# Transformer block with modulated causal attention and a routed mixture of experts

A Trainium2 kernel in raw Bass, and a series of changes to it. Each change is traced through the code, then its result is given.

The kernel runs four batches in a `Fori` loop, each through layer norm, causal attention over 16 heads, an output projection, a second norm, a shared expert and routing; afterwards 64 routed experts each gather 96 rows, transform them and add them into `out`. SP loads and stores, Pool makes constants, issues the indirect DMAs and does a few elementwise ops, the Scalar engine evacuates and activates, the Vector engine does the elementwise work and the Tensor engine the matmuls and transposes. Buffers lie at fixed offsets in SBUF, mostly with two to four slots, and `pA` to `pD` each hold two PSUM banks. All order between engines comes from named semaphores: those in `BATCH_SIGNALS` are cleared by Pool at the end of each batch, and inside a batch the Vector engine orders most dependent ops of its own with `link`, which waits on `vch` right after the op.

## The inputs

The reference program's inputs, by name, type and shape:

~~~text
L0_attn_X: float32 [4, 1024, 512]
L0_attn_Wq: float32 [512, 512]
L0_attn_bq: float32 [512]
L0_attn_Wk: float32 [512, 512]
L0_attn_bk: float32 [512]
L0_attn_Wv: float32 [512, 512]
L0_attn_bv: float32 [512]
L0_attn_Wo: float32 [512, 512]
L0_attn_bo: float32 [512]
L0_ffn_gate_w: float32 [512, 64]
L0_ffn_bias: float32 [64]
L0_ffn_w_gate: float32 [64, 512, 192]
L0_ffn_w_up: float32 [64, 512, 192]
L0_ffn_w_down: float32 [64, 192, 512]
L0_ffn_ws_gate: float32 [512, 192]
L0_ffn_ws_up: float32 [512, 192]
L0_ffn_ws_down: float32 [192, 512]
L0_c: float32 [4, 512]
L0_wmod: float32 [512, 3072]
~~~

## The kernel

This version passes the check below. Parts that the changes do not touch are left out, as marked.

~~~python
from contextlib import ExitStack
import concourse.bass as bass
from concourse import mybir
ALU = mybir.AluOpType
ACT = mybir.ActivationFunctionType
AX_X = mybir.AxisListType.X
F32 = mybir.dt.float32
F32R = mybir.dt.float32r
BF16 = mybir.dt.bfloat16
U32 = mybir.dt.uint32
P = 128
B, S, D = 4, 1024, 512
T = B * S
HEADS, DH = 16, 32
KT = D // P
NT = S // P
CH = 512
NC = S // CH
GH = P // DH
NG = HEADS // GH
E, TOPK, F = 64, 6, 192
FH = F // 2
GROUPS, GSIZE, KGROUPS = 8, 8, 4
CAP = 2 * (2 * 256 * TOPK // E)
ROUNDS = CAP // 8
EPS = 1e-5
QSCALE = float(DH) ** -0.25
ROUTE_SCALE = 2.5
BIG = 1e30
KiB = 1024
STK = 3 * DH + 1
def chunk_steps():
    return [(c, kt, max(0, kt * P - c * CH)) for c in range(NC) for kt in range((c + 1) * CH // P)]
def max_units():
    return [(i, kc, j, min(CH, (i + 1) * P - kc * CH))
            for i in reversed(range(NT)) for kc in range(i * P // CH + 1) for j in range(GH)]
STEPS = chunk_steps()
UNITS = max_units()
NS, NU = len(STEPS), len(UNITS)
DPG = NU + 1
# ... lines 41 to 54 left out
SHARE = share_units()
BATCH_SIGNALS = """xn xt hh hl vp vr qk hi lo dq df negm st ex pv od at op xg var rs h2 tr wk h2h h2l lg th gu tg hs dn pre
    val vt lst vch x0 x1 mod wv wqk qkw0 qkw1 stk0 stk1 stk2 m wo wsd xi0 xi1 hw0 hw1 ww pw0 pw1 gabo""".split()
def build(nc, x, wqkvo, bq, bk, bv, bo, gate_w, bias, w_gu, w_dn, ws_gu, ws_dn, c_t, wmod, out):
    scr_w = nc.dram_tensor("scr_w", [4, 2, P, KT * D], F32, kind="Internal").ap()
    scr_gu = nc.dram_tensor("scr_gu", [2, P, KT * 2 * F], F32, kind="Internal").ap()
    scr_dn = nc.dram_tensor("scr_dn", [2, FH, 2 * D], F32, kind="Internal").ap()
    scr_qk = nc.dram_tensor("scr_qk", [2, 2, D, S], F32, kind="Internal").ap()
    scr_one = nc.dram_tensor("scr_one", [1, GH * S], F32, kind="Internal").ap()
    scr_mod = nc.dram_tensor("scr_mod", [B, 6, D], F32, kind="Internal").ap()
    HW = D + E
    htab = nc.dram_tensor("htab", [T + CAP, HW], F32, kind="Internal").ap()
    ctx = ExitStack()
    with ctx:
        arena = ctx.enter_context(nc.sbuf_tensor("arena", [P, 207 * KiB // 4], F32))
        del arena
        base = nc.sbuf_base - 207 * KiB
        def at(name, off, shape, dt=F32):
            return nc.alloc_sbuf_tensor_at(name, shape, dt, offset=base + off)
        def pair(name):
            return ctx.enter_context(nc.psum_tensor(name, [P, 2, 512], F32))
        sems = {}
        def sem(name):
            sems[name] = ctx.enter_context(nc.semaphore("s_" + name))
            return sems[name]
        pA, pB, pC, pD = (pair(n) for n in ("pA", "pB", "pC", "pD"))
        AB = [pA, pB]
# ... lines 82 to 140 left out
        def rt(name, off, shape, dt=F32):
            return at(name, STK0 + off, shape, dt)
# ... lines 143 to 175 left out
        NW = 4
# ... lines 177 to 182 left out
        hhe = [at(f"hhe{n}", 66 * KiB + 768 * n, [CAP, F]) for n in range(2)]
        hte = [at(f"hte{n}", 68 * KiB + 768 * n, [FH, 2, CAP]) for n in range(2)]
        gbs = [at(f"gbs{n}", 70 * KiB + 2048 * n, [CAP, D]) for n in range(2)]
        ye = [at(f"ye{n}", 74 * KiB + 2048 * n, [CAP, D]) for n in range(2)]
        idc = [at(f"idc{n}", 78 * KiB + 32 * n, [CAP, 1], U32) for n in range(NW)]
        ohc = [at(f"ohc{n}", 79 * KiB + 256 * n, [3 * B, CAP], BF16) for n in range(2)]
# ... lines 189 to 196 left out
        oge = at("oge", 105 * KiB, [E, CAP])
        ohb = [at(f"ohb{n}", 106 * KiB + 256 * n, [E, CAP], BF16) for n in range(B)]
        gbr = at("gbr", 108 * KiB, [B, D])
        gbp = [at(f"gbp{n}", 110 * KiB + 1024 * n, [B, D], BF16) for n in range(3)]
        gbq = [at(f"gbq{n}", 114 * KiB + 2048 * n, [B, D]) for n in range(2)]
        for n in BATCH_SIGNALS:
            sem(n)
        batch_sems = [sems[n] for n in BATCH_SIGNALS]
        for n in ("cst", "cst_v", "ld", "wst0", "wst1", "wsp_h", "wsp_l", "wwr0", "wwr1", "modm", "modc", "modv", "mw",
                  "csil", "zr",
                  "mrg", "mch", "idt", "idx", "ohd", "g12", "pre_idx",
                  "we0", "we1", "we2", "we3", "ga0", "ga1", "ga2", "ga3", "ic", "xte", "gte", "gue", "the", "hhe",
                  "hte", "htc", "dne", "gbm", "gbs", "ye", "sc", "oc", "ech", "fgb", "pas", "end", "go_sp", "go_act", "go_dve", "go_pe"):
            sem(n)
        s = sems
        s_x, s_qkw, s_stk = [s["x0"], s["x1"]], [s["qkw0"], s["qkw1"]], [s["stk0"], s["stk1"], s["stk2"]]
        s_xi, s_hw, s_pw = [s["xi0"], s["xi1"]], [s["hw0"], s["hw1"]], [s["pw0"], s["pw1"]]
        s_we, s_ga = [s[f"we{n}"] for n in range(4)], [s[f"ga{n}"] for n in range(4)]
        s_wst, s_wwr = [s["wst0"], s["wst1"]], [s["wwr0"], s["wwr1"]]
        VCH_PER = 183
        def need(eng, name, it, n, per=None):
            eng.wait_ge(s[name], n)
        def batches(eng, body):
            with eng.Fori(0, B) as it:
                body(it)
        def end_of_batch(eng, name):
            eng.drain().then_inc(s["end"], 1)
            eng.wait_ge(s["go_" + name], 1)
            eng.sem_clear(s["go_" + name])
        splits = [(wqkvo[k], KT * D, P, scr_w[k]) for k in range(4)]
        splits += [(ws_gu, KT * 2 * F, P, scr_gu), (ws_dn, 2 * D, FH, scr_dn)]
        def store_split(sp, k):
            src, n, rows, dst = splits[k]
            sp.wait_ge(s["wsp_l"], k + 1)
            for part, t in ((0, wsh), (1, wsl)):
                sp.dma_start(dst[part], t[k % 2][0:rows, 0:n].bitcast(F32)).then_inc(s_wwr[k % 2], 16)
        def load_expert(sp, e, r, reused):
            src_g = w_gu[bass.ds(e, 1)].rearrange("o p k f -> (o p) k f")
            src_d = w_dn[bass.ds(e, 1)].rearrange("o p k f -> (o p) k f")
            if reused:
                sp.wait_ge(s["dne"], e - (NW - 1))
            sp.dma_start(weg[r][:, :, :], src_g).then_inc(s_we[r], 16)
            sp.dma_start(wed[r][:, :, :], src_d).then_inc(s_we[r], 16)
        def evac_chunk(act, it, g, c):
            need(act, "pv", it, g * NS + (4 if c == 0 else NS))
            n = g * NC + c
            if n >= 1:
                need(act, "at", it, n)
            act.activation(od[:, :, :], pC[:, :, :], ACT.Copy).then_inc(s["od"], 1)
        block = ctx.enter_context(nc.Block())
        @block.sync
        def _(sp):
# ... lines 249 to 272 left out
            def body(it):
# ... lines 274 to 282 left out
                for n, dst in ((0, sa_c), (1, ca_c)):
                    sp.dma_start(dst[:, :], mod[n].rearrange("(k p) -> p k", p=P), allow_slow_non_contiguous=True).then_inc(s["mod"], 16)
                for n, dst in ((2, ga), (4, cb1), (3, sbm), (5, gb)):
                    sp.dma_start(dst[:, :], mod[n].partition_broadcast(P)).then_inc(s["mod"], 16)
# ... lines 287 to 289 left out
                for k, dst in ((0, wq), (1, wk_)):
                    for n in range(2):
                        sp.dma_start(dst[n][:, :, :].bitcast(F32), scr_w[k, n].rearrange("p (k d) -> p k d", k=KT)).then_inc(s["wqk"], 16)
                def load_stack(g):
                    for u in range(2):
                        sp.wait_ge(s_qkw[u], 32 * (2 * g + 2))
                    for dst, t, parts in ((q_stk[g % 3], 0, (0, 1, 0)), (k_stk[g % 3], 1, (0, 0, 1))):
                        for r, part in enumerate(parts):
                            src = scr_qk[t, part, g * P:(g + 1) * P, :].rearrange("(j d) s -> d j s", d=DH)
                            sp.dma_start(dst[r * DH:(r + 1) * DH, :, :].bitcast(F32), src).then_inc(s_stk[g % 3], 16)
                    sp.dma_start(k_stk[g % 3][3 * DH:STK, :, :].rearrange("p j s -> p (j s)").bitcast(F32), scr_one).then_inc(
                        s_stk[g % 3], 16)
                for u in range(16):
# ... lines 303 to 314 left out
                def shift_row(g):
                    need(sp, "df", it, DPG * (g + 1))
                    sp.dma_start(q_stk[g % 3][3 * DH:STK, :, :].rearrange("p j s -> p (j s)").bitcast(F32),
                                 mrow[:, :].bitcast(F32)).then_inc(s["m"], 16)
# ... lines 319 to 331 left out
                def load_x(i):
                    if i >= 2:
                        need(sp, "xg", it, i - 1)
                    sp.dma_start(x_in[:, i % 2, :], xt[i]).then_inc(s_xi[i % 2], 16)
# ... lines 336 to 354 left out
            sp.dma_start(mall[:, B * CAP:2 * B * CAP], lists[E:2 * E, :]).then_inc(s["mrg"], 16)
            sp.dma_start(gbr[:, :], scr_mod[:, 5, :]).then_inc(s["fgb"], 16)
            load_expert_peeled = 3
            for e in range(load_expert_peeled):
                load_expert(sp, e, e, False)
            sp.wait_ge(s["idx"], 1)
            for n in range(3):
                sp.dma_start(gb12[B * n:B * n + B, :], gbp[n][:, :]).then_inc(s["g12"], 16)
                for b in range(B):
                    sp.dma_start(oh[B * n + b:B * n + b + 1, :], ohb[b][:, :]).then_inc(s["g12"], 16)
            load_expert(sp, 3, 3, False)
            with sp.Fori(0, (E - NW) // NW) as k:
                for r in range(NW):
                    load_expert(sp, k * NW + (NW + r), r, True)
        @block.gpsimd
        def _(pool):
# ... lines 371 to 374 left out
            pool.memset(nhalf[:, :], -0.5).then_inc(s["cst_v"], 1)
            pool.memset(ident_b[:, :], 0.0).then_inc(s["cst_v"], 1)
            pool.memset(mask_t[:, :], 0.0).then_inc(s["cst_v"], 1)
            pool.memset(zrow[:, :], 0.0).then_inc(s["zr"], 1)
            pool.memset(onev[:, :], 1.0).then_inc(s["zr"], 1)
            pool.wait_ge(s["cst_v"], 7)
            pool.affine_select(out=ident[:, :], in_=ident[:, :], compare_op=ALU.not_equal, fill=1.0, base=0,
                               pattern=[[-1, P]], channel_multiplier=1).then_inc(s["cst_v"], 1)
            pool.affine_select(out=ident_b[:, :], in_=ident_b[:, :], compare_op=ALU.not_equal, fill=1.0, base=0,
                               pattern=[[-1, P]], channel_multiplier=1).then_inc(s["cst_v"], 1)
            pool.affine_select(out=mask_t[:, :], in_=mask_t[:, :], compare_op=ALU.is_ge, fill=-BIG, base=0,
                               pattern=[[1, P]], channel_multiplier=-1).then_inc(s["cst_v"], 1)
            pool.affine_select(out=mask[:, :], in_=mask[:, :], compare_op=ALU.is_ge, fill=-BIG, base=S - P,
                               pattern=[[-1, S]], channel_multiplier=1).then_inc(s["cst_v"], 1)
            pool.affine_select(out=tri[:, :].rearrange("p (g h) -> p g h", g=GROUPS),
                               in_=tri[:, :].rearrange("p (g h) -> p g h", g=GROUPS), compare_op=ALU.is_ge, fill=0.0,
                               base=-1, pattern=[[1, GROUPS], [-1, GROUPS]], channel_multiplier=0).then_inc(s["cst_v"], 1)
            pool.iota(tokn[:, :], pattern=[[-P, NT]], base=T, channel_multiplier=-1,
                      allow_small_or_imprecise_dtypes=True).then_inc(s["cst_v"], 1)
            pool.iota(slots_f[:, :], pattern=[[1, CAP]], base=0, channel_multiplier=0,
                      allow_small_or_imprecise_dtypes=True).then_inc(s["cst_v"], 1)
            def body(it):
                need(pool, "var", it, NT)
                pool.tensor_tensor(rstd[:, :], var[:, :], nhalf[:, :], ALU.pow).then_inc(s["rs"], 1)
                need(pool, "mod", it, 16 * 7)
                pool.tensor_tensor(gabo[:, :], gabo[:, :], ga[:, :], ALU.mult).then_inc(s["gabo"], 1)
                pool.wait_ge(s["gabo"], 1)
                need(pool, "at", it, NG * NC)
                for i in range(NT):
                    pool.wait_ge(s_xi[i % 2], 16 * (i // 2) + 16)
                    if i >= 2:
                        need(pool, "h2", it, i - 1)
                    pool.tensor_tensor(od[:, i % 2, :], x_in[:, i % 2, :], gabo[:, :], ALU.add).then_inc(s["xg"], 1)
                    need(pool, "var", it, NT + i + 1)
                    pool.tensor_tensor(rstd[:, i:i + 1], var[:, i:i + 1], nhalf[:, i:i + 1], ALU.pow).then_inc(s["rs"], 1)
                pool.drain()
                pool.wait_ge(s["end"], 4)
                for x in batch_sems:
                    pool.sem_clear(x)
                pool.sem_clear(s["end"])
                for n in ("sp", "act", "dve", "pe"):
                    pool.sem_inc(s["go_" + n], 1)
            batches(pool, body)
            def gather(e, r):
                pool.tensor_copy(idc[r][:, :], idu[:, bass.ds(e, 1)]).then_inc(s["ic"], 1)
                pool.wait_ge(s["ic"], e + 1)
                pool.sem_inc(s["pas"], 1)
                pool.indirect_dma_start(gath[r][:, :], None, htab, bass.IndirectOffsetOnAxis(ap=idc[r][:, :], axis=0)).then_inc(
                    s_ga[r], 16)
            def scatter(e, r, first):
                pool.wait_ge(s["ye"], e + 1)
                if not first:
                    pool.wait_ge(s["sc"], e * 16)
                pool.sem_inc(s["pas"], 1)
                pool.indirect_dma_start(out, bass.IndirectOffsetOnAxis(ap=idc[r][:, :], axis=0), ye[r % 2][:, :], None,
                                        compute_op=ALU.add).then_inc(s["sc"], 16)
            pool.wait_ge(s["idt"], 2)
            gather(0, 0)
            gather(1, 1)
            gather(2, 2)
            scatter(0, 0, True)
            gather(3, 3)
            with pool.Fori(0, (E - NW) // NW) as k:
                for r in range(NW):
                    e = k * NW + (r + 1)
                    scatter(e, (r + 1) % NW, False)
                    gather(k * NW + (r + 4), r)
            for e in range(E - NW + 1, E):
                scatter(e, e % NW, False)
            pool.wait_ge(s["sc"], 16 * E)
        @block.scalar
        def _(act):
# ... lines 447 to 453 left out
            for n in range(6):
                act.wait_ge(s["modm"], n + 1)
                act.activation(modr[:, n, :], AB[n // 2 % 2][0:B, n % 2, :], ACT.Copy).then_inc(s["modc"], 1)
            act.wait_ge(s["cst"], 80)
            act.mul(bqs[:, :], bq_c[:, :], QSCALE).then_inc(s["csil"], 1)
# ... lines 459 to 515 left out
            def xcopy(e, r):
                act.wait_ge(s["xte"], e + 1)
                act.activation(gt[r % 2][:, :, :], pB[:, r % 2, 0:KT * CAP].rearrange("p (k q) -> p k q", k=KT),
                               ACT.Copy).then_inc(s["gte"], 1)
            def gbcopy(e, r, early):
                act.wait_ge(s["gbm"], e + 1)
                if not early:
                    act.wait_ge(s["ye"], e - 1)
                act.activation(gbs[r % 2][:, :], pD[0:CAP, 0, :], ACT.Copy).then_inc(s["gbs"], 1)
            def htcopy(e, r, early):
                act.wait_ge(s["hte"], e + 1)
                if not early:
                    act.wait_ge(s["dne"], e - 1)
                act.activation(hte[r % 2][:, :, :], pD[0:FH, 1, 0:2 * CAP].rearrange("p (k q) -> p k q", k=2),
                               ACT.Copy).then_inc(s["htc"], 1)
            def slot(e, r, more, early=False):
                act.wait_ge(s["gue"], e + 1)
                if not early:
                    act.wait_ge(s["hhe"], e - 1)
                act.activation(the[r % 2][:, :], pA[0:CAP, r % 2, 0:F], ACT.Tanh, scale=0.5).then_inc(s["the"], 1)
                if more:
                    xcopy(e + 1, r + 1)
# ... lines 538 to 557 left out
        def _(dve):
# ... lines 559 to 569 left out
            def link(ins):
                chain[0] += 1
                ins.then_inc(s["mch"], 1)
                dve.wait_ge(s["mch"], chain[0])
# ... lines 574 to 585 left out
            def body(it):
                n_ch = [0]
                def link(ins):
                    n_ch[0] += 1
                    ins.then_inc(s["vch"], 1)
                    dve.wait_ge(s["vch"], n_ch[0])
# ... lines 592 to 609 left out
                def qk_low(u):
                    need(dve, "hi", it, u + 1)
                    dve.tensor_tensor(lo_s[:, u % 2, :], wk[:, u % 2, :], hi_s[:, u % 2, :].bitcast(F32),
                                      ALU.subtract).then_inc(s["lo"], 1)
                def unit_max(g, u):
                    i, kc, j, w = UNITS[u]
                    n = g * DPG + u
                    need(dve, "dq", it, n + 1)
                    x0 = kc * CH - i * P + S - P
                    dve.tensor_tensor_reduce(pD[:, n % 2, 0:w], pD[:, n % 2, 0:w], mask[:, x0:x0 + w], 1.0, -3e38, ALU.add,
                                             ALU.max, mx[:, j, i, kc:kc + 1]).then_inc(s["df"], 1)
                def group_max(g):
                    need(dve, "df", it, g * DPG + NU)
                    link(dve.tensor_tensor(mx[:, :, 4:8, 0], mx[:, :, 4:8, 0], mx[:, :, 4:8, 1], ALU.max))
                    dve.tensor_scalar(negm[:, :].rearrange("p (j i) -> p j i", j=GH), mx[:, :, :, 0], -1.0, None,
                                      ALU.mult).then_inc(s["negm"], 1)
                    n = g * DPG + NU
                    need(dve, "dq", it, n + 1)
                    if g:
                        need(dve, "m", it, 16 * g, per=64)
                    dve.tensor_copy(mrow[:, :], pD[0:GH * NT, n % 2, 0:P]).then_inc(s["df"], 1)
                def attn_out(g, c):
                    n = g * NC + c
                    need(dve, "od", it, n + 1)
                    if n:
                        need(dve, "at", it, n)
                    link(dve.transpose(tmp[:, 0, :], od[:, 1, :]))
                    blk = tmp[:, 0, :].rearrange("p (b r) -> p b r", r=32)
                    link(dve.reciprocal(tmp[:, 1, 0:16], blk[:, :, 0]))
                    link(dve.tensor_copy(blk, tmp[:, 1, 0:16].unsqueeze(2).to_broadcast([P, 16, 32])))
                    link(dve.transpose(tmp[:, 1, :], tmp[:, 0, :]))
                    link(dve.tensor_tensor(tmp[:, 0, :], od[:, 0, :], tmp[:, 1, :], ALU.mult))
                    hi = h_hi[:, g, c * CH:(c + 1) * CH]
                    link(dve.tensor_copy(hi, tmp[:, 0, :]))
                    dve.tensor_tensor(h_lo[:, g, c * CH:(c + 1) * CH], tmp[:, 0, :], hi.bitcast(F32),
                                      ALU.subtract).then_inc(s["at"], 1)
                for u in range(8):
                    qk_low(u)
# ... lines 648 to 651 left out
                group_max(0)
                for g in range(NG):
                    at_u = 0
                    for st in range(NS):
                        if g + 1 < NG:
                            for _ in range(SHARE[st]):
                                unit_max(g + 1, at_u)
                                at_u += 1
                        if st == 5:
                            attn_out(g, 0)
                    if g + 1 < NG:
                        group_max(g + 1)
                    attn_out(g, 1)
                def tile_sum(i):
                    need(dve, "op", it, i + 1)
                    link(dve.tensor_tensor(tmp[:, 0, :], pA[:, i % 2, :], ga[:, :], ALU.mult))
                    need(dve, "xg", it, i + 1)
                    link(dve.tensor_tensor(x2_rows[:, i, :], tmp[:, 0, :], od[:, i % 2, :], ALU.add))
                    link(dve.bn_stats(stat[:, i, :], x2_rows[:, i, :]))
                    link(dve.bn_aggr(mv[:, i, :], stat[:, i, :]))
                    dve.tensor_scalar(var[:, i:i + 1], mv[:, i, 1:2], EPS, None, ALU.add).then_inc(s["var"], 1)
                def tile_norm(i):
                    need(dve, "rs", it, i + 2)
                    if i:
                        need(dve, "h2", it, i)
                    link(dve.tensor_scalar(tmp[:, 1, :], x2_rows[:, i, :], mv[:, i, 0:1], rstd[:, i:i + 1],
                                           ALU.subtract, ALU.mult))
                    link(dve.tensor_tensor(tmp[:, 1, :], tmp[:, 1, :], cb1[:, :], ALU.mult))
                    if i >= 2:
                        dve.wait_ge(s_hw[i % 2], 16 * (i // 2))
                        need(dve, "tr", it, i - 1)
                    else:
                        dve.wait_ge(s_qkw[i % 2], 256)
                    dve.tensor_tensor(h2b[:, i % 2, :], tmp[:, 1, :], sbm[:, :], ALU.add).then_inc(s["h2"], 1)
                def tile_low(i):
                    need(dve, "h2h", it, i + 1)
                    dve.tensor_tensor(h_lo[:, :, i * P:i * P + P], wk[:, i % 2, :].rearrange("p (k q) -> p k q", k=KT),
                                      h_hi[:, :, i * P:i * P + P].bitcast(F32), ALU.subtract).then_inc(s["h2l"], 1)
                for i in range(NT + 2):
                    if i < NT:
                        tile_sum(i)
                    if 1 <= i <= NT:
                        tile_norm(i - 1)
                    if i >= 2:
                        tile_low(i - 2)
                for w in range(4):
                    c, fh = w // 2, w % 2
                    need(dve, "tg", it, w + 1)
                    if w:
                        need(dve, "hs", it, w)
                    link(dve.scalar_tensor_tensor(out=tmp[0:FH, 0, :], in0=wk[0:FH, w % 2, :], scalar=1.0,
                                                  in1=pA[0:FH, w % 2, :], op0=ALU.add, op1=ALU.mult))
                    link(dve.scalar_tensor_tensor(out=tmp[0:FH, 1, :], in0=tmp[0:FH, 0, :], scalar=0.5,
                                                  in1=pB[0:FH, w % 2, :], op0=ALU.mult, op1=ALU.mult))
                    hi = hs[0][:, fh, c * CH:(c + 1) * CH]
                    link(dve.tensor_copy(hi, tmp[0:FH, 1, :]))
                    dve.tensor_tensor(hs[1][:, fh, c * CH:(c + 1) * CH], tmp[0:FH, 1, :], hi.bitcast(F32),
                                      ALU.subtract).then_inc(s["hs"], 1)
                need(dve, "hs", it, 4)
                for i in range(NT):
                    need(dve, "dn", it, i + 1)
                    if i:
                        need(dve, "pre", it, i)
                    link(dve.tensor_tensor(tmp[:, 0, :], pC[:, i % 2, :], gb[:, :], ALU.mult))
                    if i >= 2:
                        dve.wait_ge(s_pw[i % 2], 16 * (i // 2))
                    dve.tensor_tensor(pre_s[:, i % 2, :], tmp[:, 0, :], x2_rows[:, i, :], ALU.add).then_inc(s["pre"], 1)
                need(dve, "th", it, NT)
                link(dve.tensor_scalar(sc[:, :, :], th[:, :, :], 0.5, 0.5, ALU.mult, ALU.add))
                link(dve.tensor_tensor(sb_[:, :, :], sc[:, :, :], bias_b[:, :].unsqueeze(1).to_broadcast([P, NT, E]), ALU.add))
                g8 = sb_[:, :, :].rearrange("p i (g e) -> p (i g) e", e=GSIZE)
                dve.tensor_tensor(ta[:, :, :], g8[:, :, 0:4], g8[:, :, 4:8], ALU.max)
                link(dve.tensor_tensor(tb[:, :, :], g8[:, :, 0:4], g8[:, :, 4:8], ALU.min))
                hi_, lo_ = ta, tb
                for wd_, (o1, o2, o3, o4) in ((2, (tc_, td, te, tf)), (1, (ta, tb, ta, tb))):
# ... lines 727 to 729 left out
                    r2 = o2[:, :, 0:wd_]
                    r3 = o3[:, :, 0:wd_] if wd_ == 2 else ta[:, :, 2:3]
                    r4 = o4[:, :, 0:wd_] if wd_ == 2 else tb[:, :, 2:3]
                    dve.tensor_tensor(r1, a0, a1, ALU.max)
                    dve.tensor_tensor(r2, a0, a1, ALU.min)
                    link(dve.tensor_tensor(r3, b0, b1, ALU.max))
                    link(dve.tensor_tensor(r4, r2, r3, ALU.max))
                    hi_, lo_ = (o1, tf) if wd_ == 2 else (ta[:, :, 0:1], tb[:, :, 2:3])
                link(dve.tensor_tensor(gsum[:, :, :].rearrange("p i (g o) -> p (i g) o", o=1), hi_, lo_, ALU.add))
                other = gsum[:, :, :].unsqueeze(2).to_broadcast([P, NT, GROUPS, GROUPS])
# ... lines 740 to 796 left out
            for b in range(B):
                link(dve.tensor_scalar(oge[:, :], idf[:, :], float(b * S), None, ALU.is_ge))
                link(dve.scalar_tensor_tensor(out=ohb[b][:, :], in0=idf[:, :], scalar=float(b * S + S), in1=oge[:, :],
                                              op0=ALU.is_lt, op1=ALU.mult))
            dve.wait_ge(s["fgb"], 16)
            link(dve.tensor_copy(gbp[0][:, :], gbr[:, :]))
            link(dve.tensor_tensor(gbq[0][:, :], gbr[:, :], gbp[0][:, :], ALU.subtract))
# ... lines 804 to 810 left out
            def ohcopy(e, r, early):
                if not early:
                    dve.wait_ge(s["gbm"], e - 1)
                dve.tensor_copy(ohc[r % 2][:, :], oh[:, bass.ds(e * CAP, CAP)]).then_inc(s["oc"], 1)
            def gated(e, r, early):
                dve.wait_ge(s["the"], e + 1)
                if not early:
                    dve.wait_ge(s["hte"], e - 1)
                dve.scalar_tensor_tensor(out=hae[r % 2][:, :], in0=the[r % 2][:, :], scalar=1.0, in1=pA[0:CAP, r % 2, 0:F],
                                         op0=ALU.add, op1=ALU.mult).then_inc(s["ech"], 1)
                dve.wait_ge(s["ech"], e + 1)
                dve.scalar_tensor_tensor(out=hhe[r % 2][:, :], in0=hae[r % 2][:, :], scalar=0.5,
                                         in1=pA[0:CAP, r % 2, F:2 * F], op0=ALU.mult, op1=ALU.mult).then_inc(s["hhe"], 1)
            def weighted(e, r, early):
                dve.wait_ge(s["dne"], e + 1)
                dve.wait_ge(s["gbs"], e + 1)
                if not early:
                    dve.wait_ge(s["sc"], (e - 1) * 16)
                dve.scalar_tensor_tensor(out=ye[r % 2][:, :], in0=pC[0:CAP, r % 2, :], scalar=gath[r % 4][:, bass.ds(e + D, 1)],
                                         in1=gbs[r % 2][:, :], op0=ALU.mult, op1=ALU.mult).then_inc(s["ye"], 1)
            for e in range(3):
                ohcopy(e, e, e < 2)
# ... lines 833 to 842 left out
            gated(E - 1, E - 1, False)
            weighted(E - 2, E - 2, False)
            weighted(E - 1, E - 1, False)
        @block.tensor
        def _(pe):
            pe.wait_ge(s["csil"], 2)
            for n in range(6):
                if n >= 4:
                    pe.wait_ge(s["modc"], n - 3)
                for k in range(KT):
                    last = pe.matmul(AB[n // 2 % 2][0:B, n % 2, :], cts[:, k, :], wm[:, k, n * D:(n + 1) * D], start=k == 0,
                                     stop=k == KT - 1)
                last.then_inc(s["modm"], 1)
            pe.wait_ge(s["cst_v"], 14)
            pe.wait_ge(s["modc"], 6)
            def split_mm(dst, lhs, rhs, n):
                terms = [(k, a, b) for k in range(n) for a, b in ((0, 0), (1, 0), (0, 1))]
                for t, (k, a, b) in enumerate(terms):
                    last = pe.matmul(dst, lhs(a, k), rhs(b, k), start=t == 0, stop=t == len(terms) - 1)
                return last
            hT = (h_hi, h_lo)
            def body(it):
                for n in range(2 * KT):
# ... lines 866 to 868 left out
                        need(pe, "hh", it, k + 1)
                    for i in range(4):
                        last = pe.transpose(AB[k // 2][:, k % 2, i * P:i * P + P], x_rows[:, 4 * h + i, k * P:k * P + P],
                                            ident[:, :])
                    last.then_inc(s["xt"], 1)
                pe.wait_ge(s["wv"], 32)
                for i in range(NT):
                    need(pe, "hl", it, KT * (i // 4) + KT)
                    if i >= 2:
                        need(pe, "vr", it, i - 1)
                    split_mm(pC[:, i % 2, :], lambda a, k: hT[a][:, k, i * P:i * P + P], lambda b, k: wv[b][:, k, :],
                             KT).then_inc(s["vp"], 1)
                pe.wait_ge(s["wqk"], 64)
                def qk_unit(u):
                    m, t, c = u // 4, u // 2 % 2, u % 2
                    w = (wq, wk_)[t]
                    if u < 2:
                        need(pe, "vr", it, NT - 1 + u)
                    else:
                        need(pe, "hi", it, u - 1)
                    split_mm(pC[:, u % 2, :], lambda a, k: w[a][:, k, m * P:m * P + P],
                             lambda b, k: hT[b][:, k, c * CH:(c + 1) * CH], KT).then_inc(s["qk"], 1)
                def unit(g, u):
                    i, kc, j, w = UNITS[u]
                    n = g * DPG + u
                    if u == 0:
                        pe.wait_ge(s_stk[g % 3], 112 * (g // 3 + 1))
                    if n >= 2:
                        need(pe, "df", it, n - 1)
                    pe.matmul(pD[:, n % 2, 0:w], q_stk[g % 3][0:3 * DH, j, i * P:i * P + P],
                              k_stk[g % 3][0:3 * DH, j, kc * CH:kc * CH + w], start=True, stop=True).then_inc(s["dq"], 1)
                def turn_max(g):
                    n = g * DPG + NU
                    need(pe, "negm", it, g + 1)
                    pe.transpose(pD[0:GH * NT, n % 2, 0:P], negm[:, :], ident[:, :]).then_inc(s["dq"], 1)
                def scores(g, st):
                    c, kt, q0 = STEPS[st]
                    if st == 0:
                        pe.wait_ge(s["m"], 16 * (g + 1))
                    for hp in range(2):
                        v = 2 * (g * NS + st) + hp
                        if v >= 2:
                            need(pe, "ex", it, v - 1)
                        for t in range(2):
                            j = 2 * hp + t
                            last = pe.matmul(AB[v % 2][:, t, q0:CH], k_stk[g % 3][0:STK, j, kt * P:kt * P + P],
                                             q_stk[g % 3][0:STK, j, c * CH + q0:(c + 1) * CH], start=True, stop=True,
                                             skip_group_check=True)
                            if kt * P >= c * CH:
                                last = pe.matmul(AB[v % 2][:, t, q0:q0 + P], ident_b[:, :], mask_t[:, :], start=False,
                                                 stop=True, skip_group_check=True)
                        last.then_inc(s["st"], 1)
                def values(g, st):
                    c, kt, q0 = STEPS[st]
                    need(pe, "ex", it, 2 * (g * NS + st) + 2)
                    if kt == 0 and g * NC + c >= 1:
                        need(pe, "od", it, g * NC + c)
                    first, final = kt == 0, kt == (c + 1) * CH // P - 1
                    for bank in range(2):
                        for j in range(GH):
                            h = GH * g + j
                            lhs = v_rows[:, kt, h * DH:(h + 1) * DH] if bank == 0 else ones[:, :]
                            last = pe.matmul(pC[j * DH:(j + 1) * DH, bank, q0:CH], lhs, p_buf[:, st % 2, j, q0:CH],
                                             start=first, stop=final, skip_group_check=True)
                    last.then_inc(s["pv"], 1)
                for u in range(8):
# ... lines 935 to 941 left out
                need(pe, "hi", it, 16)
                for g in range(NG):
                    at_u = 0
                    for st in range(NS):
                        n = SHARE[st] if g + 1 < NG else 0
                        for _ in range(n // 2):
                            unit(g + 1, at_u)
# ... lines 949 to 961 left out
                def project(i):
                    if i >= 2:
                        need(pe, "h2", it, i - 1)
                    split_mm(pA[:, i % 2, :], lambda a, k: hT[a][:, k, i * P:i * P + P], lambda b, k: wo[b][:, k, :],
                             KT).then_inc(s["op"], 1)
                def turn(i):
                    need(pe, "h2", it, i + 1)
                    if i >= 2:
                        need(pe, "h2h", it, i - 1)
                    for k in range(KT):
                        last = pe.transpose(pB[:, i % 2, k * P:k * P + P], h2b[:, i % 2, k * P:k * P + P], ident[:, :])
                    last.then_inc(s["tr"], 1)
                def logits(i):
                    need(pe, "wk", it, i + 1)
                    if i >= 2:
                        need(pe, "th", it, i - 1)
                    for k in range(KT):
                        last = pe.matmul(pC[:, i % 2, 0:E], wk[:, i % 2, k * P:k * P + P], gw[:, k, :], start=k == 0,
                                         stop=k == KT - 1)
                    last.then_inc(s["lg"], 1)
# ... lines 982 to 1014 left out
            def turn_x(e, r, uses):
                pe.wait_ge(s_ga[r % 4], uses)
                for k in range(KT):
                    last = pe.transpose(pB[:, r % 2, k * CAP:(k + 1) * CAP], gath[r % 4][:, k * P:k * P + P],
                                        ident[0:CAP, 0:CAP])
                last.then_inc(s["xte"], 1)
            def gate_up(e, r, uses):
                pe.wait_ge(s["gte"], e + 1)
                pe.wait_ge(s_we[r % 4], uses)
                for k in range(KT):
                    last = pe.matmul(pA[0:CAP, r % 2, 0:2 * F], gt[r % 2][:, k, :], weg[r % 4][:, k, :], start=k == 0,
                                     stop=k == KT - 1)
                last.then_inc(s["gue"], 1)
            def down(e, r, early):
                pe.wait_ge(s["htc"], e + 1)
                if not early:
                    pe.wait_ge(s["ye"], e - 1)
                for k in range(2):
                    last = pe.matmul(pC[0:CAP, r % 2, :], hte[r % 2][:, k, :], wed[r % 4][:, k, :], start=k == 0, stop=k == 1)
                last.then_inc(s["dne"], 1)
                pe.wait_ge(s["oc"], e + 1)
                if not (early and r == 0):
                    pe.wait_ge(s["gbs"], e)
                pe.matmul(pD[0:CAP, 0, :], ohc[r % 2][:, :], gb12[:, :], start=True, stop=True).then_inc(s["gbm"], 1)
            def turn_h(e, r, first):
                pe.wait_ge(s["hhe"], e + 1)
                if not first:
                    pe.wait_ge(s["htc"], e)
                for k in range(2):
                    last = pe.transpose(pD[0:FH, 1, k * CAP:(k + 1) * CAP], hhe[r % 2][:, k * FH:(k + 1) * FH],
                                        ident[0:CAP, 0:CAP])
                last.then_inc(s["hte"], 1)
            turn_x(0, 0, 16)
            for e in range(3):
# ... lines 1049 to 1064 left out
def _tiles(a):
    import numpy as np
    k = a.shape[-2] // P
    a = a.reshape(*a.shape[:-2], k, P, a.shape[-1])
    return np.ascontiguousarray(np.moveaxis(a, -3, -2))
def kernel(**inputs):
# ... lines 1071 to 1093 left out
    for name, a in arrays.items():
        a = np.ascontiguousarray(a)
        feed["in_" + name] = a
        args.append(nc.dram_tensor("in_" + name, a.shape, mybir.dt.from_np(a.dtype), kind="ExternalInput").ap())
    out = nc.dram_tensor("out_0", (T + CAP, D), F32, kind="ExternalOutput").ap()
# ... lines 1099 to 1102 left out
~~~

## The check

Each version is built for the chip and then run in the instruction-level simulator with its race detector on. The run must end, and the outputs must be finite and agree with the reference within bounds. A version can fail by a data race (a PSUM bank conflict among them), a semaphore race, a deadlock, NaN or inf, wrong values, a read of memory that it has not written, or a refusal by the build. The simulator fills memory that was never written with NaN and refuses most reads of bytes that still belong to an earlier tile.

## Change 1, to the kernel above

~~~diff
--- before.py
+++ after.py
@@ -206,7 +206,7 @@
                   "csil", "zr",
                   "mrg", "mch", "idt", "idx", "ohd", "g12", "pre_idx",
                   "we0", "we1", "we2", "we3", "ga0", "ga1", "ga2", "ga3", "ic", "xte", "gte", "gue", "the", "hhe",
-                  "hte", "htc", "dne", "gbm", "gbs", "ye", "sc", "oc", "ech", "fgb", "pas", "end", "go_sp", "go_act", "go_dve", "go_pe"):
+                  "hte", "htc", "dne", "gbm", "gbs", "ye", "sc", "oc", "ech", "fgb", "end", "go_sp", "go_act", "go_dve", "go_pe"):
             sem(n)
         s = sems
         s_x, s_qkw, s_stk = [s["x0"], s["x1"]], [s["qkw0"], s["qkw1"]], [s["stk0"], s["stk1"], s["stk2"]]
@@ -418,14 +418,12 @@
             def gather(e, r):
                 pool.tensor_copy(idc[r][:, :], idu[:, bass.ds(e, 1)]).then_inc(s["ic"], 1)
                 pool.wait_ge(s["ic"], e + 1)
-                pool.sem_inc(s["pas"], 1)
                 pool.indirect_dma_start(gath[r][:, :], None, htab, bass.IndirectOffsetOnAxis(ap=idc[r][:, :], axis=0)).then_inc(
                     s_ga[r], 16)
             def scatter(e, r, first):
                 pool.wait_ge(s["ye"], e + 1)
                 if not first:
                     pool.wait_ge(s["sc"], e * 16)
-                pool.sem_inc(s["pas"], 1)
                 pool.indirect_dma_start(out, bass.IndirectOffsetOnAxis(ap=idc[r][:, :], axis=0), ye[r % 2][:, :], None,
                                         compute_op=ALU.add).then_inc(s["sc"], 16)
             pool.wait_ge(s["idt"], 2)
~~~

The change removes the semaphore `pas` and the two `pool.sem_inc` calls that raised it, in `gather` and `scatter`. Two things are to be checked: whether no engine anywhere waits on `pas`, and whether each indirect DMA still starts only after the waits on `ic`, or on `ye` and `sc`, that precede it.

The name `pas` is printed in the list of semaphores and in one `pool.sem_inc(s["pas"], 1)` each in `gather` and `scatter`, 128 increments over 64 gathers and 64 scatters. What other engines take from these transfers is handed over by other counts. `turn_x` starts with `pe.wait_ge(s_ga[r % 4], uses)`, `weighted` waits on `sc` before it rewrites `ye[r % 2]`, and Pool ends on `pool.wait_ge(s["sc"], 16 * E)`. None of these hand-offs is carried by `pas`.

The copy into `idc[r]` raises `ic` to `e + 1`, and Pool waits for that number before the gather. A scatter waits for `ye` at `e + 1`, so its rows are written, and for `sc` at `e * 16`, so all `e` earlier accumulating transfers, 16 increments each, have landed. The Trainium skill, page "DMA: Bandwidth & Descriptors", states that a semaphore wait is made on the issuing sequencer before dispatch. Each wait still precedes its transfer in Pool's program, so both orders stand.

Verdict: it passes the check.

Result: the version passed the check.

## Change 2, to the kernel above

~~~diff
--- before.py
+++ after.py
@@ -418,14 +418,12 @@
             def gather(e, r):
                 pool.tensor_copy(idc[r][:, :], idu[:, bass.ds(e, 1)]).then_inc(s["ic"], 1)
                 pool.wait_ge(s["ic"], e + 1)
-                pool.sem_inc(s["pas"], 1)
                 pool.indirect_dma_start(gath[r][:, :], None, htab, bass.IndirectOffsetOnAxis(ap=idc[r][:, :], axis=0)).then_inc(
                     s_ga[r], 16)
             def scatter(e, r, first):
                 pool.wait_ge(s["ye"], e + 1)
                 if not first:
                     pool.wait_ge(s["sc"], e * 16)
-                pool.sem_inc(s["pas"], 1)
                 pool.indirect_dma_start(out, bass.IndirectOffsetOnAxis(ap=idc[r][:, :], axis=0), ye[r % 2][:, :], None,
                                         compute_op=ALU.add).then_inc(s["sc"], 16)
             pool.wait_ge(s["idt"], 2)
@@ -697,8 +695,6 @@
                 for w in range(4):
                     c, fh = w // 2, w % 2
                     need(dve, "tg", it, w + 1)
-                    if w:
-                        need(dve, "hs", it, w)
                     link(dve.scalar_tensor_tensor(out=tmp[0:FH, 0, :], in0=wk[0:FH, w % 2, :], scalar=1.0,
                                                   in1=pA[0:FH, w % 2, :], op0=ALU.add, op1=ALU.mult))
                     link(dve.scalar_tensor_tensor(out=tmp[0:FH, 1, :], in0=tmp[0:FH, 0, :], scalar=0.5,
~~~

The change drops the `pas` increments from `gather` and `scatter`, and the Vector engine's wait on `hs` inside the loop over `w`. Two things are to be checked: whether both indirect DMAs are still held by the waits on `ic`, `ye` and `sc`, and whether `tmp[0:FH, 1, :]` is rewritten only after the previous pass's subtract has read it.

In `gather` the `tensor_copy` into `idc[r]` raises `ic`, and `pool.wait_ge(s["ic"], e + 1)` still precedes the indirect DMA. In `scatter` the waits for `ye` at `e + 1` and, after the first, for `sc` at `e * 16` precede the accumulating DMA. The dropped increments came after these waits and held nothing back themselves.

In the loop over `w`, the pass ends with a subtract that reads `tmp[0:FH, 1, :]` and raises `hs`. The next pass opens with an op that writes `tmp[0:FH, 0, :]`, whose last reader was linked in the pass before. That opening op stands behind the subtract in the same queue, a strict FIFO, and is itself linked: the Vector engine waits for its `vch` increment before it issues the op that writes `tmp[0:FH, 1, :]`. The Trainium skill, page "VectorE: DVE Perf Modes", says that a semaphore or one intervening op each removes a stale same-engine read-after-write; here the order is write-after-read, and both stand between the read and the write. After the loop `need(dve, "hs", it, 4)` covers the fourth subtract.

Verdict: it passes the check.

Result: the version passed the check.

## Change 3, on top of change 1

~~~diff
--- before.py
+++ after.py
@@ -629,8 +629,6 @@
                 def attn_out(g, c):
                     n = g * NC + c
                     need(dve, "od", it, n + 1)
-                    if n:
-                        need(dve, "at", it, n)
                     link(dve.transpose(tmp[:, 0, :], od[:, 1, :]))
                     blk = tmp[:, 0, :].rearrange("p (b r) -> p b r", r=32)
                     link(dve.reciprocal(tmp[:, 1, 0:16], blk[:, :, 0]))
@@ -670,8 +668,6 @@
                     dve.tensor_scalar(var[:, i:i + 1], mv[:, i, 1:2], EPS, None, ALU.add).then_inc(s["var"], 1)
                 def tile_norm(i):
                     need(dve, "rs", it, i + 2)
-                    if i:
-                        need(dve, "h2", it, i)
                     link(dve.tensor_scalar(tmp[:, 1, :], x2_rows[:, i, :], mv[:, i, 0:1], rstd[:, i:i + 1],
                                            ALU.subtract, ALU.mult))
                     link(dve.tensor_tensor(tmp[:, 1, :], tmp[:, 1, :], cb1[:, :], ALU.mult))
@@ -695,8 +691,6 @@
                 for w in range(4):
                     c, fh = w // 2, w % 2
                     need(dve, "tg", it, w + 1)
-                    if w:
-                        need(dve, "hs", it, w)
                     link(dve.scalar_tensor_tensor(out=tmp[0:FH, 0, :], in0=wk[0:FH, w % 2, :], scalar=1.0,
                                                   in1=pA[0:FH, w % 2, :], op0=ALU.add, op1=ALU.mult))
                     link(dve.scalar_tensor_tensor(out=tmp[0:FH, 1, :], in0=tmp[0:FH, 0, :], scalar=0.5,
@@ -708,8 +702,6 @@
                 need(dve, "hs", it, 4)
                 for i in range(NT):
                     need(dve, "dn", it, i + 1)
-                    if i:
-                        need(dve, "pre", it, i)
                     link(dve.tensor_tensor(tmp[:, 0, :], pC[:, i % 2, :], gb[:, :], ALU.mult))
                     if i >= 2:
                         dve.wait_ge(s_pw[i % 2], 16 * (i // 2))
~~~

The change removes four waits of the Vector engine on its own semaphores: `at` in `attn_out`, `h2` in `tile_norm`, and `hs` and `pre` in two later loops. Two things are to be checked: whether `attn_out` overwrites `tmp[:, 0, :]` only after the previous call's subtract has read it, and whether the `pre` loop does so only after the previous add into `pre_s`.

Call `n` of `attn_out` waits for `od` at `n + 1`. `evac_chunk` raises that count only after `need(act, "at", it, n)`, so the subtract of call `n - 1` has read `tmp[:, 0, :]`. In the `pre` loop the multiply that writes `tmp[:, 0, :]` directly follows the add that reads it, with only `dn` awaited between them. No printed wait orders them, but they lie later in the body than `tile_norm`.

In `tile_norm(i)` the first op writes `tmp[:, 1, :]`, which the add of `tile_norm(i - 1)` reads. For `i` from 1 to 6, `tile_sum(i + 1)` runs between them and its links wait past that add. At step 8 there is no `tile_sum`. `tile_norm(7)` waits for `rs` at 9; Pool's pass 7 waited for `h2` at 6 and for `var` at 16, raised by `tile_sum(7)` ahead of `tile_norm(6)`. `tile_low(5)` has no link. The seventh `h2` add is uncovered: a data race. By the Trainium skill, page "VectorE: DVE Perf Modes", one intervening op removes a stale same-engine read-after-write; in this write-after-read `tile_low(5)` stands between, yet no awaited count covers the add, and the race detector reports it.

Verdict: it fails with a data race.

Result: the version failed with a data race.

~~~text
RaceCondition: Single-core race (core 0)
WRITE(tmp_82) without proper synchronization with prior op READ(tmp_82) which is DVE instruction #604, but this WRITE is only synchronized with DVE instructions through #603.
Prior Instruction I-2371 : DVE TensorTensor wait:S[s_tr]>=5 out=[dt.float32@h2b_83_set:[[1024, 128], [1, 512]]] in=[dt.float32@tmp_82_set+512:[[1024, 128], [1, 512]], dt.float32@sbm_87_set:[[512, 128], [1, 512]]] op=AluOpType.add  update:S[s_h2]++1
[cut]
~~~

## Change 4, to the kernel above

~~~diff
--- before.py
+++ after.py
@@ -425,7 +425,6 @@
                 pool.wait_ge(s["ye"], e + 1)
                 if not first:
                     pool.wait_ge(s["sc"], e * 16)
-                pool.sem_inc(s["pas"], 1)
                 pool.indirect_dma_start(out, bass.IndirectOffsetOnAxis(ap=idc[r][:, :], axis=0), ye[r % 2][:, :], None,
                                         compute_op=ALU.add).then_inc(s["sc"], 16)
             pool.wait_ge(s["idt"], 2)
@@ -631,8 +630,6 @@
                 def attn_out(g, c):
                     n = g * NC + c
                     need(dve, "od", it, n + 1)
-                    if n:
-                        need(dve, "at", it, n)
                     link(dve.transpose(tmp[:, 0, :], od[:, 1, :]))
                     blk = tmp[:, 0, :].rearrange("p (b r) -> p b r", r=32)
                     link(dve.reciprocal(tmp[:, 1, 0:16], blk[:, :, 0]))
~~~

The change removes the `pas` increment from `scatter`, keeping the one in `gather`, and removes the wait on `at` in `attn_out`. Two things are to be checked: whether the scatter into `out` still starts only after its waits on `ye` and `sc`, and whether the first transpose of `attn_out` overwrites `tmp[:, 0, :]` only after the previous call's subtract has read it.

In `scatter`, Pool's program now runs `pool.wait_ge(s["ye"], e + 1)`, then for every scatter but the first `pool.wait_ge(s["sc"], e * 16)`, then the indirect DMA. `ye` at `e + 1` means that `weighted` has written the rows of expert `e`. `sc` at `e * 16` means that all `e` earlier scatters have raised their 16 each and landed. Pool passes both waits before it issues the accumulate into `out`, and the removed increment came behind them.

Calls of `attn_out` are numbered `n = g * NC + c`, 0 to 7, and each ends with a subtract that reads `tmp[:, 0, :]` and raises `at` by one. Call `n` still begins with `need(dve, "od", it, n + 1)`. The increment of `od` numbered `n + 1` comes from `evac_chunk`, which for `n >= 1` runs `need(act, "at", it, n)` before its activation. So `od` at `n + 1` already implies `at` at `n`, that is, the subtract of call `n - 1` is complete. The first transpose writes `tmp[:, 0, :]` only after that.

Verdict: it passes the check.

Result: the version passed the check.
